# A change to a kernel

A Trainium2 kernel in raw Bass. Each change is traced through the code before it is run; then its result is given, and at the end why.

## The inputs

The reference program's inputs, by name, type and shape:

~~~text
x: float32 [6250, 256]
src: int32 [100000]
dst: int32 [100000]
edge_attr_16: float32 [100000, 16]
edge_attr_4: float32 [100000, 4]
L0_gnn_W_n: float32 [256, 256]
L0_gnn_attn_l: float32 [8, 32, 4]
L0_gnn_attn_r: float32 [8, 32, 4]
L0_gnn_attn_m: float32 [8, 16, 4]
L1_gnn_pW0: float32 [256, 256]
L1_gnn_pb0: float32 [256]
L1_gnn_lW0: float32 [256, 256]
L1_gnn_lb0: float32 [256]
L1_gnn_rW0: float32 [256, 256]
L1_gnn_pW1: float32 [256, 256]
L1_gnn_pb1: float32 [256]
L1_gnn_lW1: float32 [256, 256]
L1_gnn_lb1: float32 [256]
L1_gnn_rW1: float32 [256, 256]
L1_gnn_pW2: float32 [256, 256]
L1_gnn_pb2: float32 [256]
L1_gnn_lW2: float32 [256, 256]
L1_gnn_lb2: float32 [256]
L1_gnn_rW2: float32 [256, 256]
L1_gnn_ln_w: float32 [256]
L1_gnn_ln_b: float32 [256]
~~~

## The kernel

This version passes the check below. Parts that the changes do not touch are left out, as marked.

~~~python
import numpy as np
import concourse.bass as bass
from concourse import mybir
from contextlib import ExitStack
from itertools import count
fp32 = mybir.dt.float32
int32 = mybir.dt.int32
ALU = mybir.AluOpType
ACT = mybir.ActivationFunctionType
AX = mybir.AxisListType
P = 128
N, E, D = 6250, 100000, 256
HEADS, HD, KINDS, FEATS = 8, 32, 4, 16
LAYERS = 3
BLOCKS = -(-N // P)
TILES = 7
CHUNK = TILES * P
CHUNKS = -(-E // CHUNK)
SLOTS = 4
ROUNDS = CHUNKS // SLOTS
assert CHUNKS == ROUNDS * SLOTS and ROUNDS % 2 == 0
TABLE = BLOCKS * P + P
# ... lines 23 to 26 left out
GROUP = 7
DELAY = 2
STARTS = [SUPER * q // GROUP for q in range(GROUP)]
GROUPS = BLOCKS // GROUP
assert BLOCKS == GROUP * GROUPS and CHUNKS == SUPER * SUPERS and SUPERS == GROUPS
HW = HD + 1
WIDE = HEADS * HW
ROW = WIDE + HEADS * KINDS
SUMC = WIDE + 1
# ... lines 36 to 44 left out
        self.sem, self.buffers = sem, buffers
    def done(self, n):
        return self.buffers + n + 1
    def free(self, n):
        return n + 1
def phase(nc, name, **sems):
    stack = ExitStack()
    made = Mem()
    made.of = {}
    name = f"{name}{next(PHASE_NUMBERS)}"
    for key, buffers in sems.items():
        sem = nc.alloc_semaphore(f"{name}_{key}")
        made.of[key] = sem if buffers is None else Count(sem, buffers)
        if buffers:
            nc.gpsimd.sem_inc(sem, buffers)
    handles = [c.sem if isinstance(c, Count) else c for c in made.of.values()]
    def clear():
        nc.clear_and_free_semaphores(handles)
        nc.all_engine_barrier()
    stack.callback(clear)
    nc.all_engine_barrier()
    return stack, stack.enter_context(nc.Block()), made.of
def hold(eng, sem, value):
    eng.wait_ge(sem, value)
    eng.nop(nofuse=True)
def group_rows(ap):
    return ap.rearrange("(g j p) d -> g p j d", p=P, j=GROUP)
def rounds(eng, body):
    with eng.Fori(0, ROUNDS - 1) as i:
# ... lines 74 to 77 left out
def setup(nc, m, a):
    stack, block, s = phase(nc, "setup", zeroed=0, iota=0, loaded=None, tr_w=0, wt_done=0, fold=0, done_v=0, dv=0, conv=0,
                            zrows=0, zstored=None, flag=0, flag_far=0, fstored=None,
                            odd=0, odd_sum=0, odd_max=0)
    with stack:
        @block.gpsimd
# ... lines 84 to 90 left out
        @block.sync
        def _(sp):
            def load(out, in_):
                sp.dma_start(out, in_).then_inc(s["loaded"], 16)
            load(m.w_node[:, :, 0:D], a["L0_gnn_W_n"].rearrange("(k p) n -> p k n", p=P))
            sp.wait_ge(s["zeroed"].sem, 1)
            for t in range(TILES):
                load(m.attn_edge[t * FEATS:(t + 1) * FEATS, t, :].rearrange("f (h n) -> f h n", n=KINDS),
                     a["L0_gnn_attn_m"].rearrange("h f t -> f h t"))
            for l in range(LAYERS):
                for half, w in ((0, f"L1_gnn_pW{l}"), (1, f"L1_gnn_rW{l}")):
                    load(m.w_pr[:, l, :, half * D:(half + 1) * D], a[w].rearrange("(k p) n -> p k n", p=P))
                for half, w in ((0, f"L1_gnn_pb{l}"), (1, f"L1_gnn_lb{l}")):
                    load(m.bias[:, l, half * D:(half + 1) * D], a[w][None, :].to_broadcast([P, D]))
                load(m.w_l[:, l], a[f"L1_gnn_lW{l}"].rearrange("(k p) n -> p k n", p=P))
# ... lines 106 to 121 stand in the diff
                act.dma_start(out, in_).then_inc(s["loaded"], 16)
            load(m.src[:], a["src"])
# ... lines 124 to 132 stand in the diff
                for h in range(HEADS):
                    at = (h % 4) * HD
                    col = side * HEADS * KINDS + h * KINDS
                    load(m.attn_diag[at:at + HD, h // 4, col:col + KINDS], a[w][h])
        loads = 16 * (1 + TILES + 5 * LAYERS + 2 + 8 + 2 * HEADS)
        @block.vector
        def _(dve):
# ... lines 140 to 145 stand in the diff
            nc.vector.memset(m.run_max, 0.0)
            nc.vector.memset(m.carry[:], 0.0)
            nc.vector.memset(m.sums_out, 0.0).then_inc(s["dv"].sem, 1)
            dve.wait_ge(s["iota"].sem, 1)
            nc.vector.tensor_scalar(m.ident[:], m.step[:], 0.0, None, ALU.is_equal).then_inc(s["dv"].sem, 1)
            dve.wait_ge(s["loaded"], loads)
            nc.vector.tensor_copy(m.first_f, m.first_all).then_inc(s["conv"].sem, 1)
            dve.wait_ge(s["conv"].sem, 1)
            nc.vector.tensor_scalar(m.window_p[:], m.first_f, m.iota_p[:, 0:1], None, ALU.add)
            nc.vector.memset(m.shift_by[:], 0.0).then_inc(s["conv"].sem, 1)
            dve.wait_ge(s["conv"].sem, 2)
            nc.vector.tensor_tensor(m.shift_by[:, 1:CHUNKS], m.first_f[:, 1:CHUNKS], m.first_f[:, 0:CHUNKS - 1], ALU.subtract)
            nc.vector.tensor_tensor(m.dst_rel[:].rearrange("p (c t) -> p c t", t=TILES),
                                    m.dst.rearrange("p (c t) -> p c t", t=TILES),
                                    m.first_f[:, :, None].to_broadcast([P, CHUNKS, TILES]), ALU.subtract)
# ... lines 161 to 166 stand in the diff
            dve.wait_ge(s["odd"].sem, 1)
            nc.vector.tensor_tensor(m.odd_span, m.last_all, m.odd_span, ALU.is_ge).then_inc(s["odd"].sem, 1)
            dve.wait_ge(s["odd"].sem, 2)
            nc.vector.tensor_reduce(m.odd[:], m.odd_all, AX.X, ALU.add).then_inc(s["odd"].sem, 1)
            dve.wait_ge(s["tr_w"].sem, 1)
            for j in range(2):
                last = nc.vector.tensor_copy(m.w_nodeT[:, j, :], m.ps[:, j, 0:D])
            last.then_inc(s["wt_done"].sem, 1)
            dve.wait_ge(s["fold"].sem, 1)
            nc.vector.tensor_copy(m.w_node[:, :, D:D + 2 * HEADS * KINDS],
                                  m.ps[:, 2:4, 0:2 * HEADS * KINDS]).then_inc(s["done_v"].sem, 1)
            dve.wait_ge(s["odd_sum"].sem, 1)
            nc.vector.tensor_copy(m.irregular[:], m.ps[0:1, 4, 0:1]).then_inc(s["done_v"].sem, 1)
            dve.wait_ge(s["done_v"].sem, 2)
        @block.tensor
        def _(pe):
            pe.wait_ge(s["odd"].sem, 3)
            nc.tensor.matmul(m.ps[0:1, 4, 0:1], m.odd[:], m.ones[:], start=True, stop=True).then_inc(s["odd_sum"].sem, 1)
            pe.wait_ge(s["loaded"], loads)
            pe.wait_ge(s["dv"].sem, 2)
            for k in range(2):
                for j in range(2):
                    last = nc.tensor.transpose(m.ps[:, j, k * P:(k + 1) * P],
                                               m.w_node[:, k, j * P:(j + 1) * P], m.ident[:])
            last.then_inc(s["tr_w"].sem, 1)
            pe.wait_ge(s["wt_done"].sem, 1)
            for k in range(2):
                for j in range(2):
# ... lines 195 to 220 stand in the diff
            at = j * 2 + k
            last = nc.tensor.transpose(m.ps[:, at // 4, (at % 4) * P:(at % 4 + 1) * P],
                                       rows[:, j, k * P:(k + 1) * P], m.ident[:])
    return last
def copy_transposed(nc, m):
    return nc.scalar.activation(m.hT.rearrange("p j k n -> p (j k n)"),
                                m.ps[:, 0:4, :].rearrange("p b n -> p (b n)")[:, 0:GROUP * D], ACT.Copy)
# ... lines 228 to 243 stand in the diff
                pool.wait_ge(s["evac"].sem, s["evac"].done((g + 1) * GROUP - 1))
                group_dma(pool, table, g, m.table_rows, store=True).then_inc(s["stored"], 16)
                group_dma(pool, right, g, m.right_rows, store=True).then_inc(s["stored"], 16)
                pool.wait_ge(s["stored"], 32 * (g + 1))
# ... lines 248 to 258 stand in the diff
                    out = m.ps[:, 4 + j % 4, :]
                    nc.vector.tensor_copy(m.table_rows[:, j, 0:WIDE].rearrange("p (h c) -> p h c", c=HW)[:, :, 0:HD],
# ... lines 261 to 281 stand in the diff
                    for k in range(2):
# ... lines 283 to 288 stand in the diff
        for half in range(2):
            for k in range(SLOTS):
                c = (r * 2 + half) * SLOTS + k
                hold(pool, s["rows_used"].sem, s["rows_used"].free(c))
                if k == 0:
                    nc.gpsimd.tensor_copy(m.index[:, half, :], m.src[:, bass.ds((r * 2 + half) * batch, batch)]).then_inc(s["index"].sem, 1)
                    hold(pool, s["index"].sem, s["index"].done(r * 2 + half))
                for t in range(TILES):
                    at = k * TILES + t
                    pool.indirect_dma_start(m.ring[:, k, t, 0:cols], None, table,
                                            bass.IndirectOffsetOnAxis(ap=m.index[:, half, at:at + 1], axis=0)).then_inc(s[f"rows{k}"], 16)
def window(eng, m, c):
    return eng.value_load(m.first[0:1, bass.ds(c, 1)], min_val=0, max_val=BLOCKS * P - 1)
def store_window(sp, m, s, c, slot, table, cols):
    first = window(sp, m, c)
    sp.wait_ge(s["kept"].sem, s["kept"].done(c))
    sp.dma_start(table[bass.ds(first, P), 0:cols], m.sums_out[:, slot, 0:cols]).then_inc(s["stored"], 16)
    hold(sp, s["stored"], 16 * c + 16)
    sp.sem_inc(s["store"].sem, 1)
def one_hot_of(nc, dve, m, s, c, k, wait):
    dve.wait_ge(s["summed"].sem, s["summed"].free(c))
    nc.vector.tensor_scalar(m.shift_mat[:, k % 2, :], m.step[:], m.shift_by[:, bass.ds(c, 1)], None, ALU.is_equal)
    nc.vector.tensor_tensor(m.one_hot[:, k % 2], m.iota_row[:, None, :].to_broadcast([P, TILES, P]),
                            m.dst_rel[:, bass.ds(c * TILES, TILES)][:, :, None].to_broadcast([P, TILES, P]),
                            ALU.is_equal).then_inc(s["onehot"].sem, 1)
def sum_tiles(nc, m, k, cols, tiles):
    for t in tiles:
        last = nc.tensor.matmul(m.ps[:, 6 + k % 2, 0:cols], m.one_hot[:, k % 2, t, :], m.ring[:, k, t, 0:cols],
                                start=(t == 0), stop=False)
    return last
NODE_SEMS = dict(htrans=1, ht=1, proj=1, evac=1, relu=0, put=None, put_free=1)
def there(n):
    return not isinstance(n, int) or 0 <= n < BLOCKS
def supersteps(eng, chunk, first, second):
    def superstep(g, left):
        for j in range(SUPER):
            chunk(g * (SUPER // SLOTS) + j // SLOTS, j % SLOTS, left + SUPER - 1 - j)
            for q, start in enumerate(STARTS):
                if j == start:
                    first(g * GROUP + q - DELAY)
                if j == start + 1:
                    second(g * GROUP + q - DELAY)
    superstep(0, SUPER)
    with eng.Fori(1, SUPERS - 1) as g:
        superstep(g, SUPER)
    superstep(SUPERS - 1, 0)
    for n in range(BLOCKS - DELAY, BLOCKS + 2):
        first(n)
        second(n)
def blocks_alone(eng, first, second):
    for n in range(-1, 2):
        first(n)
        second(n)
    with eng.Fori(2, BLOCKS - 1) as n:
        first(n)
        second(n)
    for n in range(BLOCKS - 1, BLOCKS + 2):
        first(n)
# ... lines 347 to 351 left out
def transpose_block(nc, m, bank, rows):
    for k in range(2):
        last = nc.tensor.transpose(m.ps[:, bank, k * P:(k + 1) * P], rows[:, k * P:(k + 1) * P], m.ident[:])
    return last
def project_transposed(nc, act, m, s, n):
    act.wait_ge(s["htrans"].sem, s["htrans"].done(n))
    act.wait_ge(s["proj"].sem, s["proj"].free(n))
    nc.scalar.activation(m.b_hT[:], m.ps[:, 4, 0:D], ACT.Copy).then_inc(s["ht"].sem, 1)
def project_relu(nc, act, m, s, n):
    act.wait_ge(s["evac"].sem, s["evac"].done(n))
    nc.scalar.activation(m.b_msg[:], m.b_msg[:], ACT.Relu).then_inc(s["relu"].sem, 1)
def project_transpose(nc, pe, m, s, n):
    pe.wait_ge(s["h"].sem, s["h"].done(n))
    pe.wait_ge(s["ht"].sem, s["ht"].free(n))
    transpose_block(nc, m, 4, m.b_h).then_inc(s["htrans"].sem, 1)
def project_multiply(nc, pe, m, s, l, n):
    pe.wait_ge(s["ht"].sem, s["ht"].done(n))
    pe.wait_ge(s["evac"].sem, s["evac"].free(n))
    for k in range(2):
        last = nc.tensor.matmul(m.ps[:, 5, :], m.b_hT[:, k * P:(k + 1) * P], m.w_pr[:, l, k, :], start=(k == 0), stop=(k == 1))
    last.then_inc(s["proj"].sem, 1)
def project_bias(nc, dve, m, s, l, n):
# ... lines 374 to 376 left out
    nc.vector.tensor_tensor(of_block(m.root, n), m.ps[:, 5, D:2 * D], m.bias[:, l, D:2 * D], ALU.add).then_inc(s["evac"].sem, 1)
def project_store(sp, m, s, table, n):
    sp.wait_ge(s["relu"].sem, s["relu"].done(n))
    sp.dma_start(block_rows(table, n), m.b_msg[:]).then_inc(s["put"], 16)
    hold(sp, s["put"], 16 * n + 16)
    sp.sem_inc(s["put_free"].sem, 1)
def norm_statistics(nc, dve, m, s, rows, n):
    nc.vector.bn_stats(m.b_bn[:], rows).then_inc(s["stats"].sem, 1)
    hold(dve, s["stats"].sem, s["stats"].done(n))
    nc.vector.bn_aggr(m.b_mv[:], m.b_bn[:]).then_inc(s["mv"].sem, 1)
def norm_scale(nc, dve, m, s, n):
    dve.wait_ge(s["std"].sem, s["std"].done(n))
    nc.vector.reciprocal(m.b_rstd[:], m.b_std[:]).then_inc(s["rstd"].sem, 1)
    dve.wait_ge(s["rstd"].sem, s["rstd"].done(n))
    nc.vector.scalar_tensor_tensor(m.b_shift[:], m.b_mv[:, 0:1], -1.0, m.b_rstd[:], ALU.mult, ALU.mult).then_inc(s["shift"].sem, 1)
def norm_sqrt(nc, act, m, s, n):
    act.wait_ge(s["mv"].sem, s["mv"].done(n))
    nc.scalar.activation(m.b_std[:], m.b_mv[:, 1:2], ACT.Sqrt, bias=m.eps_ln[:, 0:1]).then_inc(s["std"].sem, 1)
def norm_apply(nc, act, m, s, rows, func, n):
    act.wait_ge(s["shift"].sem, s["shift"].done(n))
    act.wait_ge(s["h_free"].sem, s["h_free"].free(n))
    nc.scalar.activation(m.b_h[:], rows, func, bias=m.b_shift[:, 0:1], scale=m.b_rstd[:, 0:1]).then_inc(s["h"].sem, 1)
NORM_SEMS = dict(stats=0, mv=0, std=0, rstd=0, shift=0)
class AttentionNodes:
    sems = dict(NODE_SEMS, **NORM_SEMS, sums=None, floors=0, recips=0, norm=1, x1=1, x1_put=None, x1_free=1, h=1)
    @staticmethod
    def sync(nc, sp, m, a, s):
        def first(n):
            pass
        def second(n):
            if there(n - 2):
                project_store(sp, m, s, m.tables[0], n - 2)
            if there(n):
                sp.wait_ge(s["x1"].sem, s["x1"].done(n))
                sp.dma_start(block_rows(m.x1, n), m.b_o[:]).then_inc(s["x1_put"], 16)
                hold(sp, s["x1_put"], 16 * n + 16)
                sp.sem_inc(s["x1_free"].sem, 1)
            if there(n + 1):
                sp.wait_ge(s["x1"].sem, s["x1"].free(n + 1))
                sp.dma_start(m.b_sums[:, 0:SUMC], block_rows(m.sums, n + 1)).then_inc(s["sums"], 16)
                sp.dma_start(m.b_x[:], block_rows(a["x"], n + 1)).then_inc(s["sums"], 16)
        return first, second
    @staticmethod
    def tensor(nc, pe, m, s):
        def first(n):
# ... lines 422 to 428 left out
    def vector(nc, dve, m, s):
        def first(n):
# ... lines 431 to 434 left out
            dve.wait_ge(s["sums"], 32 * n + 32)
# ... lines 436 to 440 left out
            nc.vector.reciprocal(m.b_weight[:], m.b_weight[:]).then_inc(s["recips"].sem, 1)
# ... lines 442 to 444 left out
            nc.vector.tensor_tensor(m.b_o[:].rearrange("p (h c) -> p h c", c=HD), heads[:, :, 0:HD],
                                    m.b_weight[:, :, None].to_broadcast([P, HEADS, HD]), ALU.mult).then_inc(s["norm"].sem, 1)
            dve.wait_ge(s["norm"].sem, s["norm"].done(n))
            nc.vector.tensor_tensor(m.b_o[:], m.b_o[:], m.b_x[:], ALU.add).then_inc(s["x1"].sem, 1)
            hold(dve, s["x1"].sem, s["x1"].done(n))
# ... lines 450 to 455 left out
    def scalar(nc, act, m, s):
        def first(n):
# ... lines 458 to 467 left out
class LayerNodes:
    def __init__(self, l):
        self.l, self.final = l, l == LAYERS - 1
        self.sems = dict(agg=None, atrans=1, at=1, lmm=1, o=1, norm2=0, root2=0, floor=0, recip=0, h=1)
        if self.final:
            self.sems.update(NORM_SEMS, x1=None, y=0, aff=0, affb=0, out=1, put=None, put_free=1)
        else:
            self.sems.update(NODE_SEMS, ey=0, e1=0, er=0)
    def sync(self, nc, sp, m, a, s):
        def first(n):
            if self.final:
# ... lines 479 to 483 left out
                if there(n):
                    sp.dma_start(m.b_x[:], block_rows(m.x1, n)).then_inc(s["x1"], 16)
        def second(n):
            if not self.final and there(n - 2):
                project_store(sp, m, s, m.tables[self.l + 1], n - 2)
            if there(n + 1):
                sp.wait_ge(s["atrans"].sem, s["atrans"].free(n + 1))
                sp.dma_start(m.b_sums[:, 0:D], block_rows(m.agg_dram, n + 1)).then_inc(s["agg"], 16)
        return first, second
    def tensor(self, nc, pe, m, s):
        def first(n):
# ... lines 495 to 500 left out
        def second(n):
            if there(n):
                pe.wait_ge(s["at"].sem, s["at"].done(n))
                pe.wait_ge(s["o"].sem, s["o"].free(n))
                for k in range(2):
                    last = nc.tensor.matmul(m.ps[:, 2, 0:D], m.b_aT[:, k * P:(k + 1) * P], m.w_l[:, self.l, k, :],
                                            start=(k == 0), stop=(k == 1))
                last.then_inc(s["lmm"].sem, 1)
# ... lines 509 to 511 left out
    def vector(self, nc, dve, m, s):
        def first(n):
            if not self.final and there(n - 2):
                project_bias(nc, dve, m, s, self.l + 1, n - 2)
        def second(n):
            if there(n):
                dve.wait_ge(s["lmm"].sem, s["lmm"].done(n))
                nc.vector.scalar_tensor_tensor(m.b_o[:], m.ps[:, 2, 0:D], m.inv_deg[:, bass.ds(n, 1)], of_block(m.root, n),
                                               ALU.mult, ALU.add).then_inc(s["o"].sem, 1)
# ... lines 521 to 523 left out
            nc.vector.tensor_scalar(m.b_norm[:], m.b_norm[:], NORM_EPS, -1.0, ALU.max, ALU.mult).then_inc(s["floor"].sem, 1)
            dve.wait_ge(s["floor"].sem, s["floor"].done(n))
            nc.vector.reciprocal(m.b_inv_norm[:], m.b_norm[:]).then_inc(s["recip"].sem, 1)
            if not self.final:
                dve.wait_ge(s["ey"].sem, s["ey"].done(n))
                nc.vector.tensor_scalar(m.b_ey[:], m.b_ey[:], 1.0, -1.0, ALU.add, ALU.mult).then_inc(s["e1"].sem, 1)
                dve.wait_ge(s["e1"].sem, s["e1"].done(n))
                nc.vector.reciprocal(m.b_ey[:], m.b_ey[:]).then_inc(s["er"].sem, 1)
                dve.wait_ge(s["er"].sem, s["er"].done(n))
                dve.wait_ge(s["htrans"].sem, s["htrans"].free(n))
                nc.vector.scalar_tensor_tensor(m.b_h[:], m.b_o[:], m.b_inv_norm[:, 0:1], m.b_ey[:], ALU.mult, ALU.mult).then_inc(s["h"].sem, 1)
            else:
                dve.wait_ge(s["recip"].sem, s["recip"].done(n))
                nc.vector.tensor_scalar(m.b_ey[:], m.b_o[:], m.b_inv_norm[:, 0:1], -1.0, ALU.mult, ALU.mult).then_inc(s["y"].sem, 1)
                hold(dve, s["y"].sem, s["y"].done(n))
# ... lines 539 to 541 left out
                nc.vector.tensor_tensor(m.b_h[:], m.b_h[:], m.ln_w[:], ALU.mult).then_inc(s["aff"].sem, 1)
# ... lines 543 to 545 left out
                dve.wait_ge(s["x1"], 16 * n + 16)
                nc.vector.tensor_tensor(m.b_h[:], m.b_h[:], m.b_x[:], ALU.add).then_inc(s["out"].sem, 1)
        return first, second
    def scalar(self, nc, act, m, s):
        def first(n):
# ... lines 551 to 558 left out
        def second(n):
            if there(n):
# ... lines 561 to 563 left out
                nc.scalar.activation(m.b_norm[:], m.b_norm2[:], ACT.Sqrt).then_inc(s["root2"].sem, 1)
                if not self.final:
                    act.wait_ge(s["recip"].sem, s["recip"].done(n))
                    nc.scalar.activation(m.b_ey[:], m.b_o[:], ACT.Exp, scale=m.b_inv_norm[:, 0:1]).then_inc(s["ey"].sem, 1)
# ... lines 568 to 571 left out
def nodes_alone(nc, m, a, name, nodes):
    stack, block, s = phase(nc, name, **nodes.sems)
# ... lines 574 to 586 left out
def layer(nc, m, a, l):
    nodes = LayerNodes(l)
    stack, block, s = phase(nc, f"layer{l}", rows0=None, rows1=None, rows2=None, rows3=None, index=0, rows_used=SLOTS,
                            onehot=0, summed=2, kept=2, stored=None, store=2, **nodes.sems)
# ... lines 591 to 627 left out
def attention(nc, m, a):
    nodes = AttentionNodes
    stack, block, s = phase(nc, "attend", rows0=None, rows1=None, rows2=None, rows3=None, index=0, rows_used=SLOTS,
                            edges0=None, edges1=None, edges2=None, edges3=None, oht=0, right=SLOTS, kinds=1, masked=0, red=0, leaky=SLOTS,
                            xt=1, fwd=2, bwd=SLOTS, mt=1, drop=1, diff=1, expd=0, fallen=2, weighed=0,
                            onehot=0, summed=2, scaled=2, kept=2, stored=None, store=2, **nodes.sems)
# ... lines 634 to 647 left out
    with stack:
# ... lines 649 to 652 left out
        def _(sp):
            def load(i, k):
                c = i * SLOTS + k
                first = window(sp, m, c)
                sp.wait_ge(s["right"].sem, s["right"].free(c))
                sp.wait_ge(s["leaky"].sem, s["leaky"].free(c))
                sp.wait_ge(s["bwd"].sem, s["bwd"].free(c))
                sem = s[f"edges{k}"]
                sp.dma_start(m.dst_bc[:, k, :], a["dst_edges"][bass.ds(c, 1)].to_broadcast([P, CHUNK])).then_inc(sem, 16)
                sp.dma_start(m.right[:, k, :], m.right_dram[bass.ds(first, P)]).then_inc(sem, 16)
                sp.dma_start(m.e_featT[:, k, :], featT[bass.ds(c, 1)].rearrange("o f e -> (o f) e")).then_inc(sem, 16)
                sp.dma_start(m.e_mask[:, k, :], mask[bass.ds(c, 1)].rearrange("o p n -> (o p) n")).then_inc(sem, 16)
                sp.dma_start(m.flags[:, k, 0:CHUNK], m.flag_rows[bass.ds(c, 1)].to_broadcast([HEADS, CHUNK])).then_inc(sem, 16)
# ... lines 666 to 673 left out
        def _(pe):
            def to_heads(i, k):
# ... lines 676 to 678 left out
                for t in range(TILES):
                    last = nc.tensor.transpose(m.ps[0:HEADS, 1 + t // 4, (t % 4) * P:(t % 4 + 1) * P],
                                               m.score[:, k % 2, t, :], m.ident[:])
                last.then_inc(s["xt"].sem, 1)
            def scores(i, k):
# ... lines 684 to 689 left out
                for t in range(TILES):
                    last = nc.tensor.matmul(m.ps[:, 0, t * 32:(t + 1) * 32], m.one_hotT[:, t * P:(t + 1) * P],
                                            m.right[:, k, :], start=False, stop=(t == TILES - 1))
                last.then_inc(s["right"].sem, 1)
            def to_edges(i, k):
# ... lines 695 to 697 left out
                hold(pe, s["drop"].sem, s["drop"].done(c))
                nc.tensor.matmul(m.ps[:, 3, FALL:FALL + HEADS], m.drop[:, 0:1].to_broadcast([HEADS, P]),
                                 m.ident[0:HEADS, 0:HEADS], start=True, stop=True)
                for t in range(TILES):
                    last = nc.tensor.transpose(m.ps[:, 3, t * HEADS:(t + 1) * HEADS],
                                               m.seg_max[:, t * P:(t + 1) * P], m.ident[0:HEADS, 0:HEADS])
                last.then_inc(s["mt"].sem, 1)
            def step(score, weigh, total):
# ... lines 706 to 720 left out
                if total:
                    sum_tiles(nc, m, k, SUMC, range(TILES - 1, TILES)).then_inc(s["rows_used"].sem, 1)
# ... lines 723 to 727 left out
        def _(dve):
            def step(score, weigh, total):
# ... lines 730 to 736 left out
                if total:
# ... lines 738 to 740 left out
                    nc.vector.tensor_tensor(ring_heads[k][:, :, :, 0:HD], ring_heads[k][:, :, :, 0:HD],
                                            ring_heads[k][:, :, :, HD:HW].to_broadcast([P, TILES, HEADS, HD]),
                                            ALU.mult).then_inc(s["weighed"].sem, 1)
                if weigh:
# ... lines 745 to 747 left out
                    nc.vector.tensor_tensor_scan(m.run_max[:, bslot, :], m.flags[:, bk, 0:CHUNK],
                                                 m.ps[0:HEADS, 1:3, :].rearrange("p b n -> p (b n)")[:, 0:CHUNK],
                                                 m.run_max[:, 1 - bslot, CHUNK - 1:CHUNK], ALU.add, ALU.max).then_inc(s["fwd"].sem, 1)
# ... lines 751 to 755 left out
                if score:
                    dve.wait_ge(s["right"].sem, s["right"].done(ac))
                    dve.wait_ge(s[f"rows{ak}"], 16 * TILES * (ai + 1))
                    nc.vector.tensor_tensor(m.kinds, m.ps[:, 0, 0:TILES * 32].rearrange("p (t c) -> p t c", c=32),
                                            m.ring[:, ak, :, WIDE:ROW], ALU.add).then_inc(s["kinds"].sem, 1)
# ... lines 761 to 764 left out
                if score:
# ... lines 766 to 768 left out
                    nc.vector.tensor_tensor(kinds4, kinds4, mask4, ALU.mult).then_inc(s["masked"].sem, 1)
# ... lines 770 to 780 left out
                if score:
                    dve.wait_ge(s["red"].sem, s["red"].done(ac))
                    nc.vector.scalar_tensor_tensor(m.score[:, aslot], m.score0, SLOPE, m.score0, ALU.mult, ALU.max).then_inc(s["leaky"].sem, 1)
                if weigh:
                    nc.vector.memset(m.ring[:, bk, :, WIDE:SUMC], 1.0)
            def rescale(i, k):
# ... lines 787 to 791 left out
                nc.vector.tensor_tensor(m.carry[:, 0:WIDE].rearrange("p (h c) -> p h c", c=HW),
                                        m.sums_out[:, slot, 0:WIDE].rearrange("p (h c) -> p h c", c=HW),
                                        m.fall[:, k % 2, :, None].to_broadcast([P, HEADS, HW]), ALU.mult).then_inc(s["scaled"].sem, 1)
            pipeline(dve, step, nodes.vector(nc, dve, m, s))
        @block.scalar
        def _(act):
            def keep(c, parity):
# ... lines 799 to 801 left out
                nc.scalar.activation(m.sums_out[:, parity, 0:SUMC], m.ps[:, 6 + parity, 0:SUMC], ACT.Copy).then_inc(s["kept"].sem, 1)
            def step(score, weigh, total):
# ... lines 804 to 806 left out
                if weigh:
# ... lines 808 to 810 left out
                    nc.scalar.activation(ring_heads[k][:, :, :, HD], m.diff, ACT.Exp, scale=1.0 / 3.0).then_inc(s["expd"].sem, 1)
                    act.wait_ge(s["scaled"].sem, s["scaled"].free(c))
                    nc.scalar.activation(m.fall[:, k % 2, :], m.ps[:, 3, FALL:FALL + HEADS], ACT.Exp, scale=1.0 / 3.0).then_inc(s["fallen"].sem, 1)
# ... lines 814 to 816 left out
def any_tile(nc, m, a, name, cols, table, into, attend):
    stack, block, s = phase(nc, name, edges=None, edges_free=1, index=0, got=None, scores=0, sT=0, sTc=0, rowmax=0,
# ... lines 819 to 822 left out
    with stack:
        @block.sync
        def _(sp):
            with sp.Fori(0, tiles) as t:
                sp.wait_ge(s["edges_free"].sem, s["edges_free"].free(t))
                sp.dma_start(m.g_dst_bc, m.dst_tiles[bass.ds(t, 1)].to_broadcast([P, P])).then_inc(s["edges"], 16)
# ... lines 829 to 831 left out
        def _(pool):
            with pool.Fori(0, tiles) as t:
                hold(pool, s["uniq"].sem, s["uniq"].done(t))
# ... lines 835 to 845 left out
                hold(pool, s["merged"].sem, s["merged"].done(t))
                pool.indirect_dma_start(into, bass.IndirectOffsetOnAxis(ap=m.g_once, axis=0), m.g_old[:, 0:width], None,
                                        bounds_check=TABLE - 1, oob_is_err=False).then_inc(s["put"], 16)
# ... lines 849 to 851 left out
        def _(pe):
            with pe.Fori(0, tiles) as t:
                if attend == "max":
# ... lines 855 to 860 left out
                    for h in range(HEADS):
                        last = nc.tensor.matmul(m.ps[:, 2 + h // 4, (h % 4) * P:(h % 4 + 1) * P],
                                                m.ident[0:HEADS, h:h + 1].to_broadcast([HEADS, P]), m.g_scoreT,
                                                start=True, stop=True)
                    last.then_inc(s["rowmax"].sem, 1)
# ... lines 866 to 871 left out
        def _(dve):
            with dve.Fori(0, tiles) as t:
# ... lines 874 to 891 left out
                if attend == "max":
# ... lines 893 to 899 left out
                    nc.vector.scalar_tensor_tensor(m.g_score, m.g_score0, SLOPE, m.g_score0, ALU.mult, ALU.max).then_inc(s["ready"].sem, 1)
# ... lines 901 to 907 left out
                    nc.vector.tensor_tensor(m.g_wide, wide, m.g_masked[:, None, :].to_broadcast([P, HEADS, P]), ALU.add).then_inc(s["same"].sem, 1)
# ... lines 909 to 911 left out
                else:
                    if weigh:
# ... lines 914 to 917 left out
                        nc.vector.memset(m.g_kinds, 0.0).then_inc(s["first"].sem, 1)
# ... lines 919 to 924 left out
                    width = SUMC if weigh else D
                    nc.vector.tensor_tensor(m.g_old[:, 0:width], m.g_old[:, 0:width], m.ps[:, 0, 0:width], ALU.add).then_inc(s["merged"].sem, 1)
                hold(dve, s["edges_free"].sem, s["edges_free"].done(t))
        if weigh:
            @block.scalar
            def _(act):
                with act.Fori(0, tiles) as t:
                    act.wait_ge(s["first"].sem, s["first"].done(t))
                    nc.scalar.activation(m.g_rows[:, 0:WIDE].rearrange("p (h c) -> p h c", c=HW)[:, :, HD],
                                         m.g_score, ACT.Exp, scale=1.0 / 3.0).then_inc(s["expd"].sem, 1)
def load_destinations(nc, m, a):
    stack, block, s = phase(nc, "dests", loaded=None)
    with stack:
        @block.sync
# ... lines 939 to 941 left out
def any_start(nc, m, a, table, cols, value):
    stack, block, s = phase(nc, "fill", filled=0, stored=None)
    with stack:
        @block.vector
        def _(dve):
            nc.vector.memset(m.g_old[:, 0:cols], value).then_inc(s["filled"].sem, 1)
        @block.sync
        def _(sp):
            sp.wait_ge(s["filled"].sem, 1)
            for b in range(BLOCKS + 1):
                sp.dma_start(table[b * P:(b + 1) * P], m.g_old[:, 0:cols]).then_inc(s["stored"], 16)
            sp.wait_ge(s["stored"], 16 * (BLOCKS + 1))
def build(nc, a):
# ... lines 955 to 957 left out
    m.table0 = dram("attention_table", BLOCKS * P, ROW)
    m.right_dram = dram("right_scores", TABLE, HEADS * KINDS)
    m.sums = dram("attention_sums", TABLE, SUMC)
    m.agg_dram = dram("message_sums", TABLE, D)
    m.tables = [dram(f"message_table{l}", BLOCKS * P, D) for l in range(LAYERS)]
    m.x1 = dram("x_after_attention", BLOCKS * P, D)
    m.max_dram = dram("score_maxima", TABLE, HEADS)
    m.flag_dram = dram("run_flags", CHUNKS * CHUNK)
    m.dst_tiles = a["dst_edges"].rearrange("c (t e) -> (c t) e", e=P)
    m.flag_rows = m.flag_dram.rearrange("(c n) -> c n", n=CHUNK)
    with ExitStack() as ctx:
        def sb(name, shape, dt=fp32):
            return ctx.enter_context(nc.sbuf_tensor(name, shape, dt))
# ... lines 971 to 974 left out
        m.eps_ln = sb("eps_ln", [P, 1])
        m.ones = sb("ones", [P, 1])
        m.odd = sb("odd", [P, 1])
        m.irregular = sb("irregular", [1, 1], int32)
        m.w_node = sb("w_node", [P, 2, D + 64])
        m.attn_diag = sb("attn_diag", [P, 2, 64])
        m.attn_edge = sb("attn_edge", [TILES * FEATS, TILES, HEADS * KINDS])
        m.w_pr = sb("w_pr", [P, LAYERS, 2, 2 * D])
        m.w_l = sb("w_l", [P, LAYERS, 2, D])
        m.bias = sb("bias", [P, LAYERS, 2 * D])
# ... lines 985 to 988 left out
        m.first = sb("chunk_first", [1, CHUNKS], int32)
        m.window_p = sb("window_p", [P, CHUNKS])
        m.shift_by = sb("shift_by", [P, CHUNKS])
        m.inv_deg = sb("inv_deg", [P, BLOCKS])
        m.root = sb("root", [P, BLOCKS, D])
        m.index = sb("index", [P, 2, SLOTS * TILES], int32)
        m.one_hot = sb("one_hot", [P, 2, TILES, P])
        m.shift_mat = sb("shift_mat", [P, 2, P])
        m.sums_out_t = sb("sums_out", [P, 2, SUMC])
        m.sums_out = m.sums_out_t[:]
        m.carry = sb("carry", [P, SUMC])
# ... lines 1000 to 1012 stand in the diff
        m.b_h = sb("block_h", [P, D])
        m.b_hT = sb("block_hT", [P, D])
        m.b_aT = sb("block_aT", [P, D])
        m.b_ey = sb("block_ey", [P, D])
        m.b_msg = sb("block_msg", [P, D])
        m.b_bn = sb("block_bn", [P, 6])
        m.b_mv = sb("block_mv", [P, 2])
        m.b_weight = sb("block_weight", [P, HEADS])
        m.b_std = sb("block_std", [P, 1])
        m.b_rstd = sb("block_rstd", [P, 1])
        m.b_shift = sb("block_shift", [P, 1])
        m.b_norm2 = sb("block_norm2", [P, 1])
        m.b_norm = sb("block_norm", [P, 1])
        m.b_inv_norm = sb("block_inv_norm", [P, 1])
        m.b_degree = sb("block_degree", [P, 1])
# ... lines 1028 to 1034 stand in the diff
        assert ring_cols >= size + GROUP * (ROW + 32)
        at = [0]
        def part(space, cols, dt=fp32):
            view = space[:, at[0]:at[0] + cols]
            at[0] += cols
            return view if dt is fp32 else view.bitcast(dt)
        m.w_nodeT = part(ring, 2 * D).rearrange("p (j n) -> p j n", j=2)
        m.dst = part(ring, CHUNKS * TILES, int32)
        m.lin_a = part(ring, CHUNKS * TILES, int32)
        m.lin_b = part(ring, CHUNKS * TILES, int32)
# ... lines 1045 to 1057 stand in the diff
        m.dst_bc = part(work, SLOTS * CHUNK, int32).rearrange("p (k e) -> p k e", k=SLOTS)
        m.e_featT = part(work, SLOTS * P)[0:TILES * FEATS].rearrange("p (k e) -> p k e", k=SLOTS)
        m.run_max = part(work, 2 * CHUNK)[0:HEADS].rearrange("p (k e) -> p k e", k=2)
        m.seg_max = part(work, CHUNK)[0:HEADS]
        m.flags = part(work, SLOTS * (CHUNK + 1))[0:HEADS].rearrange("p (k e) -> p k e", k=SLOTS)
        m.e_mask = part(work, SLOTS * TILES * KINDS).rearrange("p (k e) -> p k e", k=SLOTS)
        m.right = part(work, SLOTS * HEADS * KINDS).rearrange("p (k e) -> p k e", k=SLOTS)
        m.kinds = part(work, TILES * 32).rearrange("p (t c) -> p t c", t=TILES)
        m.score0 = part(work, TILES * HEADS).rearrange("p (t c) -> p t c", t=TILES)
        m.score = part(work, 2 * TILES * HEADS).rearrange("p (k t c) -> p k t c", k=2, t=TILES)
        m.diff = part(work, TILES * HEADS).rearrange("p (t c) -> p t c", t=TILES)
        at[0] = 0
        m.g_scores = root[:, 0:CHUNKS * TILES * HEADS].rearrange("p (t h) -> p t h", h=HEADS)
        m.g_rows, m.g_old = part(work, ROW), part(work, SUMC)
        m.g_same, m.g_masked = part(work, P), part(work, P)
        m.g_dst_bc = part(work, P, int32)
        m.g_featT = part(work, P)[0:FEATS]
        m.g_scoreT = part(work, P)[0:HEADS]
        m.g_wide = part(work, HEADS * P).rearrange("p (h e) -> p h e", h=HEADS)
        m.g_mask, m.g_right, m.g_kinds = part(work, KINDS), part(work, 32), part(work, 32)
        m.g_score0, m.g_score, m.g_max = part(work, HEADS), part(work, HEADS), part(work, HEADS)
        m.g_src, m.g_dst, m.g_once = part(work, 1, int32), part(work, 1, int32), part(work, 1, int32)
        m.g_dstf, m.g_dups = part(work, 1), part(work, 1)
        m.dst_all = part(work, CHUNKS * TILES, int32)
# ... lines 1082 to 1088 stand in the diff
                layer(nc, m, a, l)
        with nc.Else():
# ... lines 1091 to 1096 stand in the diff
                any_start(nc, m, a, m.agg_dram, D, 0.0)
                load_destinations(nc, m, a)
                any_tile(nc, m, a, f"any{l}", D, m.tables[l], m.agg_dram, None)
                nodes_alone(nc, m, a, f"nodes{l}", LayerNodes(l))
def kernel(**inputs):
    import concourse.bacc as _bacc
    from concourse import mybir as _mybir
    from concourse.bass_utils import run_bass_kernel_spmd as _run
    rows = CHUNKS * CHUNK
    def padded(x, n, fill):
        x = np.asarray(x)
# ... lines 1108 to 1110 left out
    floor = np.zeros((1, CHUNKS + 1), np.int32)
    for g in range(SUPERS):
        for q, start in enumerate(STARTS):
            floor[0, g * SUPER + start + 2] = (g * GROUP + q - DELAY + 2) * P
    arrays = {"chunk_floor": floor[:, 0:CHUNKS]}
    for name, value in inputs.items():
        value = np.asarray(value)
        if name == "x":
            arrays[name] = padded(value, BLOCKS * P, 0)
        elif name == "src":
            arrays[name] = padded(value, rows, 0).reshape(-1, P).T
        elif name == "dst":
            line = padded(value, rows, BLOCKS * P - 1)
# ... lines 1124 to 1126 left out
            arrays["dst_edges"] = line.reshape(CHUNKS, CHUNK)
            arrays["chunk_first"] = line[0::CHUNK].reshape(1, CHUNKS)
            arrays["chunk_last"] = line[CHUNK - 1::CHUNK].reshape(1, CHUNKS)
# ... lines 1130 to 1133 left out
        elif name == "edge_attr_4":
            arrays[name] = padded(value, rows, 0).reshape(CHUNKS, TILES, P, KINDS).transpose(0, 2, 1, 3).reshape(CHUNKS, P, TILES * KINDS)
            arrays["mask_tiles"] = padded(value, rows, 0).reshape(-1, P, KINDS)
# ... lines 1137 to 1141 left out
    a["out"] = nc.dram_tensor("out", (BLOCKS * P, D), _mybir.dt.float32, kind="ExternalOutput").ap()
# ... lines 1143 to 1145 left out
~~~

## The check

Each version is built for the chip and then run in the instruction-level simulator with its race detector on. The run must end, and the outputs must be finite and agree with the reference within bounds. A version can fail by a data race, a semaphore race, a deadlock, NaN or inf, wrong values, a read of memory that it has not written, or a refusal by the build. The simulator fills memory that was never written with NaN and refuses most reads of bytes that still belong to an earlier tile. The race detector takes semaphore waits and drains, with what follows from them, as order. Queue order serves between TensorE's matmuls and transposes, except in the row-tile case below; on another engine it does not order a compute instruction's write after an earlier compute instruction's read, whatever the distance. It also counts as data races, when nothing orders them, two engines on one PSUM bank and 32-partition quadrant, reads included; two matmuls from different row tiles of one tiling mode into one bank and quadrant; and two Pool instructions in which different Q7 cores both read or both write the same 16 partitions, the cores being counted from each operand's start partition. A wait on an engine's compute instruction covers its earlier compute instructions. Most reads of SBUF or PSUM bytes last written under another tensor's name are refused, padding included.

## Change 1, to the kernel above

~~~diff
--- before.py
+++ after.py
@@ -106,16 +106,11 @@
             load(m.ln_w[:], a["L1_gnn_ln_w"][None, :].to_broadcast([P, D]))
             load(m.ln_b[:], a["L1_gnn_ln_b"][None, :].to_broadcast([P, D]))
             sp.wait_ge(s["zrows"].sem, 1)
-            for table, row in ((m.sums, SUMC), (m.agg_dram, D)):
-                for b in range(0, BLOCKS + 1, GROUP):
-                    n = min(GROUP, BLOCKS + 1 - b)
-                    sp.dma_start(table[b * P:(b + n) * P].rearrange("(j p) d -> p j d", p=P),
-                                 m.zeros[:, 0:n * row].rearrange("p (j d) -> p j d", d=row)).then_inc(s["zstored"], 16)
-            sp.dma_start(m.right_dram[BLOCKS * P:TABLE], m.zeros[:, 0:HEADS * KINDS]).then_inc(s["zstored"], 16)
+            sp.dma_start(m.right_dram[BLOCKS * P:TABLE], m.zeros).then_inc(s["zstored"], 16)
             sp.wait_ge(s["flag_far"].sem, 1)
             sp.dma_start(m.flag_dram.rearrange("(p n) -> p n", p=P), m.lin_f).then_inc(s["fstored"], 16)
             sp.wait_ge(s["fstored"], 16)
-            sp.wait_ge(s["zstored"], 16 * (2 * -(-(BLOCKS + 1) // GROUP) + 1))
+            sp.wait_ge(s["zstored"], 16)
         @block.scalar
         def _(act):
             def load(out, in_):
@@ -124,9 +119,9 @@
             load(m.dst, a["dst"])
             load(m.lin_a, a["dst_line"])
             load(m.lin_b, a["dst_line_before"])
-            load(m.first[:], a["chunk_first"])
+            load(m.first[:, 1:CHUNKS], a["chunk_first"][:, 1:CHUNKS])
             load(m.last_all, a["chunk_last"].to_broadcast([P, CHUNKS]))
-            load(m.first_all, a["chunk_first"].to_broadcast([P, CHUNKS]))
+            load(m.first_all[:, 1:CHUNKS], a["chunk_first"][:, 1:CHUNKS].to_broadcast([P, CHUNKS - 1]))
             load(m.floor_all, a["chunk_floor"].to_broadcast([P, CHUNKS]))
             act.wait_ge(s["zeroed"].sem, 1)
             for side, w in ((0, "L0_gnn_attn_l"), (1, "L0_gnn_attn_r")):
@@ -140,6 +135,8 @@
             nc.vector.memset(m.attn_edge[:], 0.0)
             nc.vector.memset(m.attn_diag[:], 0.0).then_inc(s["zeroed"].sem, 1)
             nc.vector.memset(m.zeros, 0.0).then_inc(s["zrows"].sem, 1)
+            nc.vector.memset(m.first[:, 0:1], 0)
+            nc.vector.memset(m.first_all[:, 0:1], 0)
             nc.vector.memset(m.eps_ln[:], LN_EPS)
             nc.vector.memset(m.ones[:], 1.0)
             nc.vector.memset(m.flags, -FAR)
@@ -161,6 +158,7 @@
             nc.vector.tensor_tensor(m.lin_f, m.lin_a, m.lin_b, ALU.not_equal).then_inc(s["flag"].sem, 1)
             dve.wait_ge(s["flag"].sem, 1)
             nc.vector.tensor_scalar(m.lin_f, m.lin_f, -FAR, None, ALU.mult).then_inc(s["flag_far"].sem, 1)
+            nc.vector.tensor_scalar(m.odd_gap, m.shift_by[:], float(P), None, ALU.is_gt)
             nc.vector.tensor_tensor(m.odd_line, m.lin_a, m.lin_b, ALU.is_lt)
             nc.vector.tensor_tensor(m.odd_floor, m.first_all, m.floor_all, ALU.is_lt)
             nc.vector.tensor_scalar(m.odd_span, m.first_all, float(P), None, ALU.add).then_inc(s["odd"].sem, 1)
@@ -195,26 +193,6 @@
                     last = nc.tensor.matmul(m.ps[:, 2 + k, 0:2 * HEADS * KINDS], m.w_nodeT[:, j, k * P:(k + 1) * P],
                                             m.attn_diag[:, j, :], start=(j == 0), stop=(j == 1))
             last.then_inc(s["fold"].sem, 1)
-def ln_vector(nc, dve, m, s, x, g):
-    for j in range(GROUP):
-        last = nc.vector.bn_stats(m.bn[:, j, :], x[:, j, :])
-    last.then_inc(s["ln_stats"].sem, 1)
-    hold(dve, s["ln_stats"].sem, s["ln_stats"].done(g))
-    for j in range(GROUP):
-        last = nc.vector.bn_aggr(m.mv[:, j, :], m.bn[:, j, :])
-    last.then_inc(s["ln_mv"].sem, 1)
-    dve.wait_ge(s["ln_sqrt"].sem, s["ln_sqrt"].done(g))
-    nc.vector.reciprocal(m.rstd[:], m.std[:]).then_inc(s["ln_rstd"].sem, 1)
-    dve.wait_ge(s["ln_rstd"].sem, s["ln_rstd"].done(g))
-    nc.vector.scalar_tensor_tensor(m.shift[:], m.mv[:, :, 0], -1.0, m.rstd[:], ALU.mult, ALU.mult).then_inc(s["ln_shift"].sem, 1)
-def ln_scalar_sqrt(nc, act, m, s, g):
-    act.wait_ge(s["ln_mv"].sem, s["ln_mv"].done(g))
-    nc.scalar.activation(m.std[:], m.mv[:, :, 1], ACT.Sqrt, bias=m.eps_ln[:, 0:1]).then_inc(s["ln_sqrt"].sem, 1)
-def ln_scalar_apply(nc, act, m, s, x, out, func, g):
-    act.wait_ge(s["ln_shift"].sem, s["ln_shift"].done(g))
-    for j in range(GROUP):
-        last = nc.scalar.activation(out[:, j, :], x[:, j, :], func, bias=m.shift[:, j:j + 1], scale=m.rstd[:, j:j + 1])
-    last.then_inc(s["h"].sem, 1)
 def transpose_group(nc, m, rows):
     for j in range(GROUP):
         for k in range(2):
@@ -228,16 +206,24 @@
 def group_dma(eng, ap, g, tile, store=False):
     rows = ap[bass.ds(g, 1)].rearrange("o p j d -> (o p) j d")
     return eng.dma_start(rows, tile) if store else eng.dma_start(tile, rows)
+def groups(eng, norm, project):
+    norm(0, 0)
+    with eng.Fori(0, GROUPS // 2) as r:
+        for b in range(2):
+            norm(r * 2 + b + 1, 1 - b)
+            project(r * 2 + b, b)
+    project(GROUPS - 1, (GROUPS - 1) % 2)
 def node_features(nc, m, a):
-    stack, block, s = phase(nc, "nodes", x=None, ln_stats=0, ln_mv=0, ln_sqrt=0, ln_rstd=0, ln_shift=0, h=1, trans=1, ht=1,
+    stack, block, s = phase(nc, "nodes", x=None, ln_stats=0, ln_mv=0, ln_sqrt=0, ln_rstd=0, ln_shift=0, h=2, trans=2, ht=1,
                             mm=GROUP, evac=4, stored=None, out_free=1, zero=0)
     x_g, table, right = group_rows(a["x"]), group_rows(m.table0), group_rows(m.right_dram[0:BLOCKS * P])
     with stack:
         @block.sync
         def _(sp):
-            with sp.Fori(0, GROUPS) as g:
+            def load(g, b):
                 sp.wait_ge(s["h"].sem, s["h"].free(g))
-                group_dma(sp, x_g, g, m.x_in[:]).then_inc(s["x"], 16)
+                group_dma(sp, x_g, g, m.x_in[:, b]).then_inc(s["x"], 16)
+            groups(sp, load, lambda g, b: None)
         @block.gpsimd
         def _(pool):
             with pool.Fori(0, GROUPS) as g:
@@ -248,11 +234,21 @@
                 pool.sem_inc(s["out_free"].sem, 1)
         @block.vector
         def _(dve):
-            nc.vector.memset(m.table_rows, 0.0).then_inc(s["zero"].sem, 1)
-            dve.wait_ge(s["zero"].sem, 1)
-            with dve.Fori(0, GROUPS) as g:
+            def norm(g, b):
                 dve.wait_ge(s["x"], 16 * g + 16)
-                ln_vector(nc, dve, m, s, m.x_in, g)
+                for j in range(GROUP):
+                    last = nc.vector.bn_stats(m.bn[:, b, j, :], m.x_in[:, b, j, :])
+                last.then_inc(s["ln_stats"].sem, 1)
+                hold(dve, s["ln_stats"].sem, s["ln_stats"].done(g))
+                for j in range(GROUP):
+                    last = nc.vector.bn_aggr(m.mv[:, b, j, :], m.bn[:, b, j, :])
+                last.then_inc(s["ln_mv"].sem, 1)
+                dve.wait_ge(s["ln_sqrt"].sem, s["ln_sqrt"].done(g))
+                nc.vector.reciprocal(m.rstd[:, b, :], m.std[:, b, :]).then_inc(s["ln_rstd"].sem, 1)
+                dve.wait_ge(s["ln_rstd"].sem, s["ln_rstd"].done(g))
+                nc.vector.scalar_tensor_tensor(m.shift[:, b, :], m.mv[:, b, :, 0], -1.0, m.rstd[:, b, :],
+                                               ALU.mult, ALU.mult).then_inc(s["ln_shift"].sem, 1)
+            def project(g, b):
                 dve.wait_ge(s["out_free"].sem, s["out_free"].free(g))
                 for j in range(GROUP):
                     dve.wait_ge(s["mm"].sem, s["mm"].done(g * GROUP + j))
@@ -261,21 +257,31 @@
                                           out[:, 0:D].rearrange("p (h c) -> p h c", c=HD))
                     nc.vector.tensor_copy(m.table_rows[:, j, WIDE:ROW], out[:, D:D + 32])
                     nc.vector.tensor_copy(m.right_rows[:, j, :], out[:, D + 32:D + 64]).then_inc(s["evac"].sem, 1)
+            nc.vector.memset(m.table_rows, 0.0).then_inc(s["zero"].sem, 1)
+            dve.wait_ge(s["zero"].sem, 1)
+            groups(dve, norm, project)
         @block.scalar
         def _(act):
-            with act.Fori(0, GROUPS) as g:
-                ln_scalar_sqrt(nc, act, m, s, g)
+            def norm(g, b):
+                act.wait_ge(s["ln_mv"].sem, s["ln_mv"].done(g))
+                nc.scalar.activation(m.std[:, b, :], m.mv[:, b, :, 1], ACT.Sqrt, bias=m.eps_ln[:, 0:1]).then_inc(s["ln_sqrt"].sem, 1)
+                act.wait_ge(s["ln_shift"].sem, s["ln_shift"].done(g))
                 act.wait_ge(s["trans"].sem, s["trans"].free(g))
-                ln_scalar_apply(nc, act, m, s, m.x_in, m.h, ACT.Relu, g)
+                for j in range(GROUP):
+                    last = nc.scalar.activation(m.h[:, b, j, :], m.x_in[:, b, j, :], ACT.Relu,
+                                                bias=m.shift[:, b, j:j + 1], scale=m.rstd[:, b, j:j + 1])
+                last.then_inc(s["h"].sem, 1)
+            def project(g, b):
                 act.wait_ge(s["trans"].sem, s["trans"].done(g))
                 act.wait_ge(s["mm"].sem, s["mm"].free((g + 1) * GROUP - 1))
                 copy_transposed(nc, m).then_inc(s["ht"].sem, 1)
+            groups(act, norm, project)
         @block.tensor
         def _(pe):
-            with pe.Fori(0, GROUPS) as g:
+            def project(g, b):
                 pe.wait_ge(s["h"].sem, s["h"].done(g))
                 pe.wait_ge(s["ht"].sem, s["ht"].free(g))
-                transpose_group(nc, m, m.h).then_inc(s["trans"].sem, 1)
+                transpose_group(nc, m, m.h[:, b]).then_inc(s["trans"].sem, 1)
                 pe.wait_ge(s["ht"].sem, s["ht"].done(g))
                 for j in range(GROUP):
                     pe.wait_ge(s["evac"].sem, s["evac"].free(g * GROUP + j) if j >= 4 else s["evac"].done(g * GROUP - 1))
@@ -283,6 +289,7 @@
                         last = nc.tensor.matmul(m.ps[:, 4 + j % 4, 0:D + 64], m.hT[:, j, k, :], m.w_node[:, k, :],
                                                 start=(k == 0), stop=(k == 1))
                     last.then_inc(s["mm"].sem, 1)
+            groups(pe, lambda g, b: None, project)
 def gather_chunks(nc, pool, m, s, cols, table):
     batch = SLOTS * TILES
     with pool.Fori(0, ROUNDS // 2) as r:
@@ -1000,13 +1007,14 @@
         m.fall = sb("fall", [P, 2, HEADS])
         m.drop = sb("drop", [HEADS, 1])
         root = m.root[:].rearrange("p b c -> p (b c)")
-        m.x_in = root[:, 0:GROUP * D].rearrange("p (j c) -> p j c", c=D)
-        m.h = root[:, GROUP * D:2 * GROUP * D].rearrange("p (j c) -> p j c", c=D)
-        m.bn = sb("bn", [P, GROUP, 6])
-        m.mv = sb("mv", [P, GROUP, 2])
-        m.std = sb("std", [P, GROUP])
-        m.rstd = sb("rstd", [P, GROUP])
-        m.shift = sb("shift", [P, GROUP])
+        size = GROUP * D
+        m.x_in = root[:, 0:2 * size].rearrange("p (k j c) -> p k j c", k=2, c=D)
+        m.h = root[:, 2 * size:4 * size].rearrange("p (k j c) -> p k j c", k=2, c=D)
+        m.bn = sb("bn", [P, 2, GROUP, 6])
+        m.mv = sb("mv", [P, 2, GROUP, 2])
+        m.std = sb("std", [P, 2, GROUP])
+        m.rstd = sb("rstd", [P, 2, GROUP])
+        m.shift = sb("shift", [P, 2, GROUP])
         m.b_sums = sb("block_sums", [P, SUMC])
         m.b_x = sb("block_x", [P, D])
         m.b_o = sb("block_o", [P, D])
@@ -1028,7 +1036,6 @@
         ring_cols = SLOTS * TILES * ROW
         ring = sb("ring", [P, ring_cols])
         m.ring = ring[:].rearrange("p (k t c) -> p k t c", k=SLOTS, t=TILES)
-        size = GROUP * D
         m.hT = ring[:, 0:size].rearrange("p (j k n) -> p j k n", j=GROUP, k=2)
         m.table_rows = ring[:, size:size + GROUP * ROW].rearrange("p (j c) -> p j c", c=ROW)
         m.right_rows = ring[:, size + GROUP * ROW:size + GROUP * (ROW + 32)].rearrange("p (j c) -> p j c", c=32)
@@ -1045,13 +1052,14 @@
         m.lin_f = part(ring, CHUNKS * TILES)
         m.first_all = part(ring, CHUNKS, int32)
         m.first_f = part(ring, CHUNKS)
-        m.zeros = part(ring, GROUP * SUMC)
+        m.zeros = part(ring, HEADS * KINDS)
         m.last_all = part(ring, CHUNKS, int32)
         m.floor_all = part(ring, CHUNKS, int32)
-        m.odd_all = part(ring, CHUNKS * TILES + 2 * CHUNKS)
+        m.odd_all = part(ring, CHUNKS * TILES + 3 * CHUNKS)
         m.odd_line = m.odd_all[:, 0:CHUNKS * TILES]
         m.odd_span = m.odd_all[:, CHUNKS * TILES:CHUNKS * TILES + CHUNKS]
-        m.odd_floor = m.odd_all[:, CHUNKS * TILES + CHUNKS:]
+        m.odd_floor = m.odd_all[:, CHUNKS * TILES + CHUNKS:CHUNKS * TILES + 2 * CHUNKS]
+        m.odd_gap = m.odd_all[:, CHUNKS * TILES + 2 * CHUNKS:]
         work = sb("attention_work", [P, CHUNK * 4 + SLOTS * (2 * CHUNK + 1 + P + TILES * KINDS + HEADS * KINDS) + TILES * (32 + 4 * HEADS)])
         at[0] = 0
         m.one_hotT = part(work, CHUNK)
@@ -1082,7 +1090,7 @@
         m.ps = ctx.enter_context(nc.psum_tensor("ps", [P, 8, 512], fp32))
         setup(nc, m, a)
         node_features(nc, m, a)
-        irregular = nc.values_load(m.irregular[0:1, 0:1], min_val=0, max_val=CHUNKS * (CHUNK + 2 * P))
+        irregular = nc.values_load(m.irregular[0:1, 0:1], min_val=0, max_val=CHUNKS * (CHUNK + 3 * P))
         with nc.If(irregular < 1):
             attention(nc, m, a)
             for l in range(LAYERS):
@@ -1091,6 +1099,7 @@
             load_destinations(nc, m, a)
             any_start(nc, m, a, m.max_dram, HEADS, -FAR)
             any_tile(nc, m, a, "anymax", ROW, m.table0, m.max_dram, "max")
+            any_start(nc, m, a, m.sums, SUMC, 0.0)
             any_tile(nc, m, a, "anysum", ROW, m.table0, m.sums, "sum")
             nodes_alone(nc, m, a, "attnodes", AttentionNodes)
             for l in range(LAYERS):
~~~

### Trace

Step 1. The hunks in order.
- SP in setup: the zero stores to `m.sums` and `m.agg_dram` go. One store of `m.zeros` to the tail of `m.right_dram` remains, and the wait falls to 16.
- ACT in setup: loads of `m.first` and `m.first_all` skip column 0.
- DVE in setup: two memsets write column 0 of those two.
- DVE in setup: `m.odd_gap` is computed from `m.shift_by`.
- `ln_*` helpers are removed; `groups` is added; `h=2, trans=2` replace 1.
- SP, DVE, ACT and PE in `node_features` run through `groups`, with two halves of `m.x_in`, `m.h`, `bn`, `mv`, `std`, `rstd` and `shift`.
- Buffers are resized; `zeros` becomes 32 columns; `odd_all` grows by CHUNKS.
- The bound of `irregular` grows; `any_start` on `m.sums` joins the Else path.

Step 2. Do the removed zero stores leave unwritten rows? CHUNKS = 112, and BLOCKS*P = 6272. Every window writes 128 rows from `first`. Chunk 0 starts at 0. `odd_gap` marks any step above 128, so accepted windows leave no hole. Padding sets the last destination to 6271. A regular last chunk needs 6271 < first + 128, by the `is_ge` on `odd_span`, so its window reaches 6271. Block loads read rows 0..6271 only. The DMA writes all SUMC or D columns. The Else path fills both tables. The row coverage holds.

Step 3. Wait counts in setup. `zstored` gets one increment of 16 and the wait is 16. The load count is unchanged, since both narrowed loads still exist. `m.zeros` is `[P, 32]`, and the target is 128 rows of 32. These agree.

Step 4. Column 0 of `first_all`. `memset(m.first_all[:, 0:1], 0)` writes it, and `tensor_copy(m.first_f, m.first_all)` reads it on the same engine. Between them stand six memsets, the `ident` op, and waits on `iota` and `loaded`. ACT's loads wait only on `zeroed`, which fires before this memset, and the Pool lines are left out. So no printed semaphore covers the pair. The VectorE skill page says a same-engine read after write is unsafe when consecutive, and that one intervening DVE op removes the staleness. Seven ops intervene here. The check's wording denies queue order explicitly to a write after a read; this is a read after a write. It stays a possible data race, not a certain one.

Step 5. `odd_gap` reads `m.shift_by`. The write of `shift_by[:, 1:CHUNKS]` precedes `lin_f ... then_inc(s["flag"])`, and `dve.wait_ge(s["flag"].sem, 1)` covers it. The reduction comes after `odd` reaches 2, which covers `odd_gap`. `odd_all` has 784 + 336 columns, all written: 784 line, 112 span, 112 floor, 112 gap.

Step 6. Trips of `groups`, GROUPS = 7. `norm(0,0)`; r=0 gives norm(1,1), project(0,0), norm(2,0), project(1,1); r=2 gives norm(5,1), project(4,0), norm(6,0), project(5,1); then project(6,0). Every group occurs once and its half is g % 2.

Step 7. Reuse of halves. `h` starts at 2. Load g waits for g+1, so load 2 waits for 3, ACT's first apply. That apply follows `ln_shift`, which follows DVE's reads of x. `m.h` half: ACT waits `trans` at g+1; for g=2 that is 3, the transposes of group 0. `m.rstd` and `m.shift` half: DVE rewrites them for group 2 only after `ln_sqrt` reaches 3, on ACT's Sqrt of group 2, after ACT read the old values. Whether DVE's `x` wait really stands for load 2 needs step 9.

Step 8. Could the new order block? ACT's norm(1) needs DVE's norm(1), which precedes DVE's project(0). ACT's project(0) waits `trans` at 3 and `mm` at 7, its starting value. PE's transposes of group 0 need `h` at 3 and `ht` at 1. ACT then copies and PE multiplies. For group 1, `mm.free(13)` is 14, met by seven matmul signals. PSUM banks 0 to 3 are guarded by `ht.free(1)` = 2, ACT's copy of group 0. `mm` and `evac` keep their old guards. The last project(6,0) waits for `h` at 9, seven norms above 2. No cycle appears.

Step 9. The load semaphore. SP does `sp.wait_ge(s["h"].sem, s["h"].free(g))` and then `group_dma(sp, x_g, g, m.x_in[:, b]).then_inc(s["x"], 16)`. At g=0 the wait is for 1, at g=1 for 2, and `h` begins at 2. Both DMAs are therefore issued with nothing between them: one into half 0, one into half 1. Both add 16 to the single semaphore `x`. DVE then does `dve.wait_ge(s["x"], 16 * g + 16)`, for 16 at g=0, and `bn_stats` reads `m.x_in[:, 0]`.

Can load 1's increments meet this wait? The DMA skill page states that completion is not FIFO per issuing engine, and that with two DMAs in flight on one semaphore a wait can pass before the earlier has landed, because the later one's engine completions fill the count. With 8 units from each, `x` reads 16 while half 0 is still partly unwritten. Before the change `h=1` made load 1 wait for `h` at 2, which only the apply of group 0 reached, so just one load was ever in flight.

Step 10. Is there a hidden order? Nothing in `load` waits on `x`, and SP's `groups` call has an empty project. In the loop, load 3 waits `h` at 4, after apply 1, while load 2 may still be in flight: apply 0 released load 2, but apply 1 needs only load 1. So DVE's wait for 48 can also be met by a mixture of loads 2 and 3. The ambiguity recurs in the steady loop. The rest of the kernel keeps separate semaphores per slot (`rows{k}`, `edges{k}`) or holds on each store before the next, such as `hold(sp, s["x1_put"], 16 * n + 16)`.

Step 11. Space and operands. The four halves take 4*1792 = 7168 of root's 12544 columns. `bn`, `mv`, `std`, `rstd` and `shift` together grow by 77 columns, 308 bytes; the total cannot be formed. The new memsets write SBUF int32 with 0. `m.x_in` and `m.h` are sliced to `[P, GROUP, D]` for the DMA and transposes. `size` is now defined before its first use.

Step 12. Weighing. Coverage of the tables, loop parity, buffer reuse and progress hold. The fault that holds whatever the schedule of the compute engines is the shared `x`: loads 0 and 1 are free to be in flight together, and the wait for 16 can be met by either's increments. The unsignalled pair of step 4 comes earlier in the run but lies behind seven DVE ops and is less sure to count; it would make this a data race instead. The forecast is a semaphore race on `x`.

Verdict before the run: it fails with a semaphore race (chance of passing: 12 in 100).

### Result

The version failed with a data race.

~~~text
RaceCondition: Single-core race (core 0)
READ(ring) without proper synchronization with prior op WRITE(ring) which is DVE instruction #5, but this READ is only synchronized with DVE instructions through #2.
Prior Instruction I-133 : DVE Memset out=[dt.int32@ring_set+3648:[[8288, 128], [1, 1]]] mode=Const constant=0 
Current Instruction I-143 : DVE TensorCopy wait:S[setup0_loaded]>=784 out=[dt.float32@ring_set+3760:[[8288, 128], [1, 112]]] in=[dt.int32@ring_set+3648:[[8288, 128], [1, 112]]]  update:S[setup0_conv]++1
~~~

## Trying a fix

Step 4 found this pair. Write #5 is `memset(m.first_all[:, 0:1], 0)`; the `tensor_copy` waits `setup0_loaded` at 784, which reaches back only to #2 through `zeroed`. Both column memsets belong before that increment. Step 9's shared `x` equally lacks order, so each half gets its own semaphore.

~~~diff
--- before.py
+++ after.py
@@ -134,8 +134,8 @@
         def _(dve):
             nc.vector.memset(m.attn_edge[:], 0.0)
+            nc.vector.memset(m.first[:, 0:1], 0)
+            nc.vector.memset(m.first_all[:, 0:1], 0)
             nc.vector.memset(m.attn_diag[:], 0.0).then_inc(s["zeroed"].sem, 1)
             nc.vector.memset(m.zeros, 0.0).then_inc(s["zrows"].sem, 1)
-            nc.vector.memset(m.first[:, 0:1], 0)
-            nc.vector.memset(m.first_all[:, 0:1], 0)
             nc.vector.memset(m.eps_ln[:], LN_EPS)
             nc.vector.memset(m.ones[:], 1.0)
@@ -215,5 +215,5 @@
     project(GROUPS - 1, (GROUPS - 1) % 2)
 def node_features(nc, m, a):
-    stack, block, s = phase(nc, "nodes", x=None, ln_stats=0, ln_mv=0, ln_sqrt=0, ln_rstd=0, ln_shift=0, h=2, trans=2, ht=1,
+    stack, block, s = phase(nc, "nodes", x0=None, x1=None, ln_stats=0, ln_mv=0, ln_sqrt=0, ln_rstd=0, ln_shift=0, h=2, trans=2, ht=1,
                             mm=GROUP, evac=4, stored=None, out_free=1, zero=0)
     x_g, table, right = group_rows(a["x"]), group_rows(m.table0), group_rows(m.right_dram[0:BLOCKS * P])
@@ -223,5 +223,5 @@
             def load(g, b):
                 sp.wait_ge(s["h"].sem, s["h"].free(g))
-                group_dma(sp, x_g, g, m.x_in[:, b]).then_inc(s["x"], 16)
+                group_dma(sp, x_g, g, m.x_in[:, b]).then_inc(s[f"x{b}"], 16)
             groups(sp, load, lambda g, b: None)
         @block.gpsimd
@@ -236,5 +236,5 @@
         def _(dve):
             def norm(g, b):
-                dve.wait_ge(s["x"], 16 * g + 16)
+                dve.wait_ge(s[f"x{b}"], 8 * g + (16 - 8 * b))
                 for j in range(GROUP):
                     last = nc.vector.bn_stats(m.bn[:, b, j, :], m.x_in[:, b, j, :])
~~~

The chain `zeroed`, ACT loads, `loaded` now covers both column memsets. Groups 0, 2, 4, 6 wait for 16, 32, 48, 64 on `x0`, and groups 1, 3, 5 for 16, 32, 48 on `x1`. Load g+2 follows apply g, which follows the wait for load g, so no half has two loads in flight. One semaphore is added and no space. The main risks are a mistaken count at run time or a fault behind left-out lines; passing is likely. Chance of passing: 86 in 100.

The patched version passed the check.

The pass confirms that the reordered memsets clear the reported race; the patched version was not run on a chip. It cures the fault and keeps both halves and their overlap. The split of `x` follows step 9, but no run had the shared `x` with the memsets moved, so its need rests on the argument and not on a run. "Both column memsets belong before that increment" holds for `m.first_all` only: no printed line of `setup` reads `m.first`, and the barrier that ends the phase covers it.

## Why change 1 failed

The check's rule decides: outside TensorE, order needs a wait or a drain, and the message applies this to a read after a write. The passing kernel had no such memset. A DMA wrote every column, and the `loaded` wait covered it.

On a chip, the VectorE page measures stale same-engine reads for consecutive ops and says one intervening DVE op removes them. Seven stand here, so harm from this pair is unlikely (not run); only the checker objects.

The trace in hindsight. Step 4 found the exact pair and counted the seven ops correctly, then closed it as "a possible data race, not a certain one". It let a chip measurement about intervening ops, and the check's sentence on a write after a read, leave room for an excuse. The check grants queue order only "between TensorE's matmuls and transposes, except in the row-tile case below". The Pool lines behind `iota` are left out, but the message shows that they gave no order either, and the race came in the first phase. Step 12 then ranked it below `x` as "less sure to count".

Step 4 is also loose where it says that ACT's loads wait on `zeroed`: only those printed after that wait do. Step 10 is too wide where it says that the rest of the kernel has separate semaphores per slot or holds on each store: the loads of `m.b_sums` and `m.b_x` share `sums` with no hold, and are safe because SP waits on `x1` for block n before it issues the pair for n + 1.

Steps 9 and 10 on the shared `x` hold. With DMA increments like those on `x`, one that a wait did not count is safe only when it is ordered after the wait or after the increments that were counted, and load 1's are ordered after neither. The failing run stopped before that phase, so no run shows this fault. The patched version lacks it: `x0` and `x1` are separate, and reuse of a half still waits on `h`.

To carry over. When a change replaces part of a DMA load with a memset on the engine that later reads it, find the semaphore increment that covers the memset and the reader's wait that implies it, or a drain between the two. Intervening ops may remove staleness on the chip but are not order to this checker.
